# A change to a kernel

A Trainium2 kernel in Tile for eight cores. Each change is traced through the code before it is run; then its result is given, and at the end why.

## The inputs

From the reference program:

~~~python
kernel_name = 'mk_prb_d1_jaxref_r8_2254c7'
~~~

The reference program's inputs, by name, type and shape, before any split over the cores:

~~~text
L0_attn_x: bfloat16 [2, 1024, 512]
L0_attn_wq_a: bfloat16 [192, 512]
L0_attn_q_norm_w: bfloat16 [192]
L0_attn_wq_b: bfloat16 [6144, 192]
L0_attn_wkv_a: bfloat16 [128, 512]
L0_attn_kv_norm_w: bfloat16 [64]
L0_attn_wkv_b: bfloat16 [8192, 64]
L0_attn_wo: bfloat16 [512, 4096]
L0_ffn_w12: bfloat16 [1024, 512]
L0_ffn_b12: bfloat16 [1024]
L0_ffn_w3: bfloat16 [512, 512]
L0_ffn_b3: bfloat16 [512]
~~~

## The kernel

This version passes the check below.

~~~python
from collections import deque
import numpy as np
import ml_dtypes
import concourse.bass as bass
from concourse import mybir
BF = mybir.dt.bfloat16
F16 = mybir.dt.float16
F32 = mybir.dt.float32
AF = mybir.ActivationFunctionType
ALU = mybir.AluOpType
ET = mybir.EngineType
G8 = [list(range(8))]
C8 = ("core_a", "core_b", "hbm")
def input_shard_spec():
    return {
        "L0_attn_x": ("core_a", None, None),
        "L0_attn_wq_b": (C8, None),
        "L0_attn_wkv_b": (C8, None),
        "L0_attn_wo": (None, C8),
        "L0_ffn_w12": (C8, None),
        "L0_ffn_w3": (C8, None),
    }
def _tables():
    bf = ml_dtypes.bfloat16
    ident = np.eye(128, dtype=np.float32)
    perm = np.zeros((128, 128), np.float32)
    for hh in range(2):
        for i in range(32):
            for two in range(2):
                perm[hh * 64 + 2 * i + two, hh * 64 + two * 32 + i] = 1
    swap = np.zeros((128, 128), np.float32)
    swap[np.arange(128) ^ 32, np.arange(128)] = 1
    const = np.concatenate([ident, perm, swap], axis=1).astype(bf)
    freqs = (1.0 / 10000.0 ** (np.arange(0, 64, 2, dtype=np.float32) / np.float32(64))).astype(np.float32)
    tabk = np.zeros((4, 128, 128), np.float32)
    tabq = np.zeros((4, 128, 512), np.float32)
    mask = np.zeros((4, 128, 128), np.float32)
    p = np.arange(128)
    for j in range(4):
        tok = 4 * np.arange(256) + j
        ang = (tok[None, :].astype(np.float32) * freqs[p % 32][:, None]).astype(np.float32)
        sign = np.where((p % 64) < 32, -1.0, 1.0)[:, None]
        tabq[j, :, 0:256] = np.cos(ang)
        tabq[j, :, 256:512] = np.sin(ang) * sign
        for i in range(2):
            t = (512 * i + 4 * p + j)[:, None].astype(np.float32)
            a = (t * freqs[None, :]).astype(np.float32)
            tabk[j, :, 32 * i:32 * i + 32] = np.cos(a)
            tabk[j, :, 64 + 32 * i:96 + 32 * i] = np.sin(a)
        key = 4 * (p % 32) + p // 32
        ok = (key[:, None] <= (4 * np.arange(32) + j)[None, :]).astype(np.float32)
        mask[j] = np.tile(ok, (1, 4))
    col = np.arange(1024)
    tok = 128 * (col // 128) + 4 * (col % 32) + (col % 128) // 32
    thr = np.zeros((4, 128, 32), np.float32)
    for j in range(4):
        thr[j] = 128 * (np.arange(32) % 8)[None, :] + (4 * (p % 32) + j)[:, None]
    return const, tabk, tabq.astype(np.float16), mask.astype(bf), tok.astype(np.float32)[None, :], thr
def kernel(tc, ins, outs):
    nc = tc.nc
    out = outs[0]
    x = ins["L0_attn_x"]
    const_np, tabk_np, tabq_np, mask_np, tok_np, thr_np = _tables()
    const_d = nc.inline_tensor(const_np, name="const_tab")
    tabk_d = nc.inline_tensor(tabk_np, name="ropek_tab")
    tabq_d = nc.inline_tensor(tabq_np, name="ropeq_tab")
    tok_d = nc.inline_tensor(tok_np, name="tok_tab")
    thr_d = nc.inline_tensor(thr_np, name="thr_tab")
    mask_d = nc.inline_tensor(mask_np, name="mask_tab")
    with (
        tc.sbuf_pool(name="sb", bufs=1) as sb,
        tc.sbuf_pool(name="wk", bufs=2) as wk,
        tc.sbuf_pool(name="pt", bufs=6) as pt,
        tc.psum_pool(name="ps", bufs=1) as ps,
    ):
        def S_tile(shape, dt, name):
            return ps.tile(shape, dt, tag="S", bufs=3, name=name)
        def M_tile(shape, dt, name):
            return ps.tile(shape, dt, tag="M", bufs=2, name=name)
        W1all = sb.tile([128, 2, 8, 512], BF, name="W1all")
        kall = sb.tile([128, 8, 256], BF, name="kall")
        fall = sb.tile([128, 8, 768], BF, name="fall")
        oall = sb.tile([128, 8, 2, 512], BF, name="oall")
        og = sb.tile([128, 8 * 1026], BF, name="og")
        ogr = sb.tile([128, 8, 1024], BF, name="redo_og")
        def row(ap):
            return ap.rearrange("j p f -> p (j f)")
        cst = sb.tile([128, 384], BF, name="cst")
        wqn = sb.tile([128, 4, 192], BF, name="wqn")
        wkvb = sb.tile([128, 8, 64], BF, name="wkvb")
        wqp = sb.tile([64, 4, 192], BF, name="wqp")
        wkva = sb.tile([128, 512], BF, name="wkva")
        wqa = sb.tile([96, 2, 512], BF, name="wqa")
        w12 = sb.tile([128, 512], BF, name="w12")
        w3 = sb.tile([64, 512], BF, name="w3")
        xq = sb.tile([128, 2, 512], BF, name="xq")
        tabk = sb.tile([128, 128], F32, name="tabk")
        tabq = sb.tile([128, 512], F16, name="tabq")
        mask = sb.tile([128, 128], BF, name="mask")
        wo = sb.tile([128, 4, 512], BF, name="wo")
        kvw = sb.tile([128, 64], BF, name="kvw")
        b3 = sb.tile([128, 512], BF, name="b3")
        qnw_b = sb.tile([96, 2], BF, name="qnw_b")
        b12_b = sb.tile([128, 8], BF, name="b12_b")
        wqb = ins["L0_attn_wq_b"].rearrange("(h d) k -> d h k", h=4)
        man = tc.manual_schedule(engines={ET.PE, ET.Activation, ET.DVE, ET.Pool, ET.SP})
        col = tc.collective(replica_groups=G8, shared_outs=[W1all[:], kall[:], fall[:], oall[:], og[:], ogr[:]], sems=11, stream="w")
        ident, perm_p, perm_s = cst[:, 0:128], cst[:, 128:256], cst[:, 256:384]
        epsq = sb.tile([128, 2], F32, name="epsq")
        wd = sb.tile([128, 512], BF, name="wd")
        Cv = sb.tile([128, 8, 65], BF, name="Cv")
        def rstd_of(dst, var, eps, mul, n):
            nc.scalar.activation(out=dst, in_=var, func=AF.Abs_reciprocal_sqrt, scale=mul, bias=epsq[:, eps:eps + 1])
        with man, col as cc:
            j_sp = nc.sync.partition_id() % 4
            b_dve = nc.vector.partition_id() // 4
            nc.gpsimd.memset(wd[:], 0.0)
            nc.gpsimd.memset(epsq[:, 0:1], 1e-5)
            nc.gpsimd.memset(epsq[:, 1:2], 1e-6)
            nc.gpsimd.memset(Cv[:, :, 64:65], 1.0)
            xs = x[0].rearrange("(i p j) h -> p i j h", p=128, j=4)
            nc.scalar.dma_start(out=cst[:], in_=const_d[:, :])
            nc.scalar.dma_start(out=wkva[:], in_=ins["L0_attn_wkv_a"][:, :])
            nc.scalar.preload_act_table_set("abs_reciprocal_sqrt_and_small")
            for i in range(2):
                nc.sync.dma_start(out=xq[:, i:i + 1, :], in_=xs[:, i:i + 1, bass.ds(j_sp, 1), :].rearrange("p i j h -> p i (j h)"))
            nc.sync.dma_start(out=wqa[:], in_=ins["L0_attn_wq_a"].rearrange("(k p) h -> p k h", p=96))
            nc.sync.dma_start(out=wqp[:], in_=wqb[128:192])
            nc.sync.dma_start(out=wqn[:], in_=wqb[0:128])
            nc.sync.dma_start(out=wkvb[:], in_=ins["L0_attn_wkv_b"].rearrange("(h d) c -> d h c", d=128))
            nc.sync.dma_start(out=tabk[:], in_=row(tabk_d[bass.ds(j_sp, 1), :, :]))
            nc.sync.dma_start(out=kvw[:], in_=ins["L0_attn_kv_norm_w"].rearrange("(o c) -> o c", o=1).to_broadcast([128, 64]))
            nc.sync.dma_start(out=qnw_b[:], in_=ins["L0_attn_q_norm_w"].rearrange("(k p) -> p k", p=96))
            nc.sync.dma_start(out=wo[:], in_=ins["L0_attn_wo"].rearrange("(n p) d -> p n d", p=128))
            def loads_behind_w1():
                nc.gpsimd.memset(tabq[0:1, 0:1], 0.0)
                nc.sync.dma_start(out=tabq[:], in_=row(tabq_d[bass.ds(j_sp, 1), :, :]))
                nc.sync.dma_start(out=w12[:], in_=ins["L0_ffn_w12"][:, :])
                nc.sync.dma_start(out=w3[:], in_=ins["L0_ffn_w3"][:, :])
            def loads_behind_k():
                nc.gpsimd.memset(mask[0:1, 0:1], 0.0)
                nc.sync.dma_start(out=mask[:], in_=row(mask_d[bass.ds(j_sp, 1), :, :]))
                nc.sync.dma_start(out=b12_b[:], in_=ins["L0_ffn_b12"].rearrange("(r p) -> p r", p=128))
                nc.sync.dma_start(out=b3[:], in_=ins["L0_ffn_b3"].rearrange("(o c) -> o c", o=1).to_broadcast([128, 512]))
            s_w1, s_k, s_f, s_o, s_g = cc.sems[0:3], cc.sems[3], cc.sems[4], cc.sems[5], cc.sems[6:11]
            def send(dst, src, sem):
                inc = cc.remote_dma_broadcast_einops(dst, src, remote_sem=sem, repeat="R p f -> S p R f")
                cc.wait_inc(sem, inc, acquire=[dst])
            def bank(tag, shape, dt, name):
                return ps.tile(shape, dt, tag=tag, bufs=1, name=name)
            wps = bank("pv1", [128, 512], F32, "wps")
            def spin(n, w=512):
                for _ in range(n):
                    nc.tensor.matmul(wps[:, 0:w], wd[:, 0:128], wd[:, 0:w], start=True, stop=True)
            spin(3)
            wkvaT = sb.tile([128, 4, 128], BF, name="wkvaT")
            pst = S_tile([128, 4, 128], BF, "wkvaT_ps")
            for kc in range(4):
                nc.tensor.transpose(pst[:, kc, :], wkva[:, 128 * kc:128 * kc + 128], ident)
            nc.scalar.copy(out=wkvaT[:], in_=pst[:])
            spin(2)
            wqaT = sb.tile([128, 4, 192], BF, name="wqaT")
            pst = bank("acc", [128, 4, 192], BF, "wqaT_ps")
            for kc in range(4):
                for kh in range(2):
                    nc.tensor.transpose(pst[:, kc, 96 * kh:96 * kh + 96], wqa[:, kh, 128 * kc:128 * kc + 128], ident[0:96, 0:96])
            st = sb.tile([128, 2, 6], F32, name="st")
            mv = sb.tile([128, 2, 2], F32, name="mv")
            for i in range(2):
                nc.vector.bn_stats(out=st[:, i, :], in_=xq[:, i, :])
            for i in range(2):
                nc.vector.bn_aggr(out=mv[:, i, :], in_=st[:, i, :])
            W1 = sb.tile([96, 2, 2, 2, 128], BF, name="W1")
            peps = S_tile([96, 2, 2, 2, 64], BF, "pe_ps")
            for h in range(4):
                for kh in range(2):
                    nc.tensor.transpose(peps[:, h // 2, kh, h % 2, :], wqp[:, h, 96 * kh:96 * kh + 96], perm_p[0:64, 0:64])
            rs = sb.tile([128, 2], F32, name="rs")
            rstd_of(rs[:], mv[:, :, 1], 0, 1.0, 2)
            nc.scalar.copy(out=wqaT[:], in_=pst[:])
            xn = sb.tile([128, 2, 512], BF, name="xn")
            for i in range(2):
                nc.vector.tensor_scalar(out=xn[:, i, :], in0=xq[:, i, :], scalar1=mv[:, i, 0:1], scalar2=rs[:, i:i + 1],
                                        op0=ALU.subtract, op1=ALU.mult)
            nc.vector.tensor_copy(out=W1[:, 0, 1], in_=peps[:, 0].rearrange("a k h c -> a k (h c)"))
            send(W1all[0:96, 0, :, 256:512], W1[:, 0, 1].rearrange("a k c -> a (k c)"), s_w1[0])
            spin(1)
            xT = sb.tile([128, 4, 256], BF, name="xT")
            for i in range(2):
                px = M_tile([128, 4, 128], BF, "xT_ps")
                for kc in range(4):
                    nc.tensor.transpose(px[:, kc, :], xn[:, i, 128 * kc:128 * kc + 128], ident)
                if i == 0:
                    nc.scalar.copy(out=xT[:, :, 0:128], in_=px[:])
                else:
                    nc.vector.tensor_copy(out=xT[:, :, 128:256], in_=px[:])
            kvps = [bank(tag, [128, 2, 64], F32, "kv_ps") for tag in ("pv0", "acc")]
            for part in range(2):
                for i in range(2):
                    for kc in range(4):
                        nc.tensor.matmul(kvps[part][:, i, :], xT[:, kc, 128 * i:128 * i + 128], wkvaT[:, kc, 64 * part:64 * part + 64],
                                         start=kc == 0, stop=kc == 3)
            qcps = S_tile([96, 2, 2, 2, 64], F32, "qc_ps")
            for p in range(2):
                for kh in range(2):
                    for hh in range(2):
                        h = 2 * p + hh
                        nc.tensor.matmul(qcps[:, p, kh, 1 - hh, :], wqn[:, h, 96 * kh:96 * kh + 96], wkvb[:, 2 * h, :],
                                         start=True, stop=True)
            nc.vector.tensor_copy(out=W1[:, :, 0].rearrange("a p k c -> a p (k c)"), in_=qcps[:].rearrange("a p k h c -> a p (k h c)"))
            send(W1all[0:96, 0, :, 0:256], W1[:, 0, 0].rearrange("a k c -> a (k c)"), s_w1[1])
            loads_behind_w1()
            qaps = [alloc([128, 192], F32, "qa_ps") for alloc in (S_tile, M_tile)]
            for i in range(2):
                for kc in range(4):
                    nc.tensor.matmul(qaps[i][:], xT[:, kc, 128 * i:128 * i + 128], wqaT[:, kc, :], start=kc == 0, stop=kc == 3)
            ssq = sb.tile([128, 4], F32, name="ssq")
            junk = sb.tile([128, 192], F32, name="junk")
            for i in range(2):
                nc.scalar.activation(out=junk[:, 0:64], in_=kvps[0][:, i, :], func=AF.Square, scale=64.0 ** -0.5,
                                     accum_out=ssq[:, i:i + 1])
            for i in range(2):
                nc.scalar.activation(out=junk[:], in_=qaps[i][:], func=AF.Square, scale=192.0 ** -0.5,
                                     accum_out=ssq[:, 2 + i:3 + i])
            krs = sb.tile([128, 4], F32, name="krs")
            rstd_of(krs[:], ssq[:], 1, 1.0, 4)
            kcat = sb.tile([128, 2, 128], BF, name="kcat")
            kpay = sb.tile([128, 256], BF, name="kpay")
            pe = kvps[1][:].rearrange("p i (f two) -> p two i f", two=2)
            rt = sb.tile([128, 2, 2, 2, 32], F32, name="rt")
            for t in range(2):
                tab = tabk[:, 64 * t:64 * t + 64].rearrange("p (i f) -> p i f", i=2)
                for two in range(2):
                    nc.vector.tensor_tensor(out=rt[:, t, two], in0=pe[:, two], in1=tab, op=ALU.mult)
            nc.vector.tensor_tensor(out=kcat[:, :, 0:32], in0=rt[:, 0, 0], in1=rt[:, 1, 1], op=ALU.subtract)
            nc.vector.tensor_tensor(out=kcat[:, :, 32:64], in0=rt[:, 1, 0], in1=rt[:, 0, 1], op=ALU.add)
            kTps = S_tile([128, 256], BF, "kT_ps")
            for i in range(2):
                nc.vector.scalar_tensor_tensor(out=kcat[:, i, 64:128], in0=kvps[0][:, i, :], scalar=krs[:, i:i + 1], in1=kvw[:],
                                               op0=ALU.mult, op1=ALU.mult)
            woT = sb.tile([128, 4, 512], BF, name="woT")
            wops = [bank(("pv1", "acc")[hp], [128, 2, 512], BF, "wo_ps") for hp in range(2)]
            def wo_trans(hp):
                for hh in range(2):
                    h = 2 * hp + hh
                    for nb in range(4):
                        nc.tensor.transpose(wops[hp][:, hh, 128 * nb:128 * nb + 128], wo[:, nb, 128 * h:128 * h + 128], ident)
            wo_trans(0)
            wo_trans(1)
            for i in range(2):
                nc.tensor.transpose(kTps[:, 128 * i:128 * i + 128], kcat[:, i, :], ident)
            qan = sb.tile([128, 2, 192], BF, name="qan")
            for i in range(2):
                nc.scalar.activation(out=qan[:, i, :], in_=qaps[i][:], func=AF.Copy, scale=krs[:, 2 + i:3 + i])
            nc.scalar.preload_act_table_set("exp_and_others")
            nc.vector.tensor_copy(out=kpay[:], in_=kTps[:])
            send(kall[:], kpay[:], s_k)
            loads_behind_k()
            qnw = sb.tile([96, 2], F32, name="qnw")
            nc.vector.tensor_copy(out=qnw[:], in_=qnw_b[:])
            qaT = sb.tile([96, 2, 256], BF, name="qaT")
            qTps = [alloc([96, 256], BF, "qT_ps") for alloc in (S_tile, M_tile)]
            for kh in range(2):
                for i in range(2):
                    nc.tensor.transpose(qTps[kh][:, 128 * i:128 * i + 128], qan[:, i, 96 * kh:96 * kh + 96], ident)
            for kh in range(2):
                nc.vector.tensor_scalar(out=qaT[:, kh, :], in0=qTps[kh][:], scalar1=qnw[:, kh:kh + 1], scalar2=None, op0=ALU.mult)
            nc.vector.tensor_copy(out=W1[:, 1, 1], in_=peps[:, 1].rearrange("a k h c -> a k (h c)"))
            send(W1all[0:96, 1], W1[:, 1].rearrange("a t k c -> a (t k c)"), s_w1[2])
            nc.vector.tensor_copy(out=woT[:, 2:4, :], in_=wops[1][:])
            QA_all = sb.tile([128, 4, 8, 4, 32], BF, name="QA_all")
            QB_all = sb.tile([128, 4, 8, 4, 32], BF, name="QB_all")
            QAs = [QA_all[:, sp] for sp in range(4)]
            QBs = [QB_all[:, sp] for sp in range(4)]
            cosq = [tabq[:, 128 * tb:128 * tb + 128].unsqueeze(1).to_broadcast([128, 4, 128]) for tb in range(2)]
            sinq = [tabq[:, 256 + 128 * tb:384 + 128 * tb].unsqueeze(1).to_broadcast([128, 4, 128]) for tb in range(2)]
            def qp_mm(sp, tb, ty, alloc):
                p, u = sp // 2, sp % 2
                pq = alloc([128, 4, 128], F32, f"q{ty}_ps")
                for rr in range(4):
                    for kh in range(2):
                        nc.tensor.matmul(pq[:, rr, :], W1all[0:96, p, 4 * u + rr, ty * 256 + kh * 128:ty * 256 + kh * 128 + 128],
                                         qaT[:, kh, 128 * tb:128 * tb + 128], start=kh == 0, stop=kh == 1)
                return pq
            def qv(t, lo, tb):
                return t[lo:lo + 64, 4 * tb:4 * tb + 4].rearrange("p g h m -> p h g m")
            def sv(t, lo):
                return t[lo:lo + 64].rearrange("p h (g m) -> p h g m", m=32)
            def qc_evict(sp, tb, pqc):
                nc.scalar.copy(out=qv(QBs[sp], 0, tb), in_=sv(pqc, 0))
                nc.vector.tensor_copy(out=qv(QAs[sp], 64, tb), in_=sv(pqc, 64))
            def rope_cos(raw, tb, eng):
                t1 = wk.tile([128, 4, 128], BF, tag="t1", bufs=6, name="t1")
                eng.tensor_tensor(out=t1[:], in0=raw, in1=cosq[tb], op=ALU.mult)
                return t1
            def rope_sin(swp, tb):
                t2 = wk.tile([128, 4, 128], BF, tag="t2", name="t2")
                nc.vector.tensor_tensor(out=t2[:], in0=swp, in1=sinq[tb], op=ALU.mult)
                return t2
            def rope_add(sp, tb, t1, t2):
                nc.vector.tensor_tensor(out=qv(QAs[sp], 0, tb), in0=sv(t1, 0), in1=sv(t2, 0), op=ALU.add)
                nc.gpsimd.tensor_tensor(out=qv(QBs[sp], 64, tb), in0=sv(t1, 64), in1=sv(t2, 64), op=ALU.add)
                ready_q.add((tb, sp))
            def qproj_pe(sp, tb, pq=None):
                if pq is None:
                    pq = qp_mm(sp, tb, 1, E_tile)
                raw = wk.tile([128, 4, 128], BF, tag="raw", bufs=4, name="raw")
                if tb:
                    nc.scalar.copy(out=raw[:], in_=pq[:])
                else:
                    nc.vector.tensor_copy(out=raw[:], in_=pq[:])
                t1 = rope_cos(raw[:], tb, nc.gpsimd)
                swp = wk.tile([128, 4, 128], BF, tag="swp", bufs=4, name="swp")
                for a in range(4):
                    b = a ^ 1
                    nc.sync.dma_start(out=swp[32 * a:32 * a + 32], in_=raw[32 * b:32 * b + 32])
                push(0, lambda: rope_add(sp, tb, t1, rope_sin(swp[:], tb)), at=now[0] + (6 if now[0] < 8 else 12))
            def qproj_c(sp, tb, pq=None):
                qc_evict(sp, tb, pq or qp_mm(sp, tb, 0, E_tile))
            ready_q = set()
            fillers = deque()
            now = [0]
            def push(cost, fn, *args, at=0, ready=lambda: True, front=False):
                (fillers.appendleft if front else fillers.append)((at, cost, lambda: fn(*args), ready))
            def next_filler(step, credit):
                for f in fillers:
                    if f[0] <= step and (f[1] == 0 or credit > 0) and f[3]():
                        fillers.remove(f)
                        return f
                return None
            n_early = [0]
            def E_tile(shape, dt, name):
                n_early[0] += 1
                if n_early[0] % 3 == 0 and now[0] < 33:
                    return bank("acc", shape, dt, name)
                return M_tile(shape, dt, name)
            KA = sb.tile([128, 8, 4, 32], BF, name="KA")
            KB = sb.tile([128, 8, 4, 32], BF, name="KB")
            def k_select(K, flip):
                for lo, hi in (((0, 128),) if not flip else ((0, 64), (64, 128))):
                    src = (lo + 64 * flip) % 128
                    nc.vector.tensor_copy(out=K[lo:hi].rearrange("p k j m -> p j k m"),
                                          in_=kall[src:src + hi - lo, bass.ds(b_dve * 4, 4), :].rearrange("p j (k m) -> p j k m", m=32))
            pqe = qp_mm(0, 1, 1, M_tile)
            pqc = qp_mm(0, 1, 0, S_tile)
            raw = wk.tile([128, 4, 128], BF, tag="raw", bufs=4, name="raw")
            nc.scalar.copy(out=raw[:], in_=pqe[:])
            sw = bank("pv0", [128, 4, 128], F32, "sw_ps")
            nc.tensor.matmul(sw[:], perm_s, raw[:].rearrange("p r f -> p (r f)"), start=True, stop=True)
            nc.scalar.copy(out=qv(QAs[0], 64, 1), in_=sv(pqc, 64))
            nc.scalar.copy(out=qv(QBs[0], 0, 1), in_=sv(pqc, 0))
            t1 = rope_cos(raw[:], 1, nc.vector)
            t2 = rope_sin(sw[:], 1)
            k_select(KA, 0)
            rope_add(0, 1, t1, t2)
            k_select(KB, 1)
            fpay = sb.tile([128, 768], BF, name="fpay")
            pq1 = [qp_mm(1, 1, 1, M_tile), qp_mm(1, 1, 0, M_tile)]
            pst = bank("pv0", [128, 768], BF, "f_ps")
            for kc in range(4):
                nc.tensor.transpose(pst[:, 128 * kc:128 * kc + 128], w12[:, 128 * kc:128 * kc + 128], ident)
            for mc in range(4):
                nc.tensor.transpose(pst[:, 512 + 64 * mc:576 + 64 * mc], w3[:, 128 * mc:128 * mc + 128], ident[0:64, 0:64])
            nc.vector.tensor_copy(out=fpay[:], in_=pst[:])
            KAf = KA[:].rearrange("p k j m -> p k (j m)")
            KBf = KB[:].rearrange("p k j m -> p k (j m)")
            def values():
                cps = bank("acc", [128, 8, 64], BF, "c_ps")
                for k in range(8):
                    nc.tensor.transpose(cps[:, k, :], KBf[0:64, k, :], ident[0:64, 0:64])
                nc.vector.tensor_copy(out=Cv[:, :, 0:64], in_=cps[:])
            opay = sb.tile([128, 2, 512], BF, name="opay")
            def wo_absorb(p):
                pso = E_tile([128, 512], F32, "ov_ps")
                for hh in range(2):
                    h = 2 * p + hh
                    nc.tensor.matmul(pso[64 * hh:64 * hh + 64, :], wkvb[:, 2 * h + 1, :], woT[:, h, :], start=True, stop=True)
                nc.vector.tensor_copy(out=opay[:, p, :], in_=pso[:])
            def send_outs():
                send(oall[:].rearrange("p r a f -> p r (a f)"), opay[:].rearrange("p a f -> p (a f)"), s_o)
            b12 = sb.tile([128, 8], F32, name="b12")
            b12h = sb.tile([128, 8], F32, name="b12h")
            xb = sb.tile([128, 2, 512], F32, name="xb")
            x4 = sb.tile([128, 4, 256], BF, name="x4")
            osb = sb.tile([128, 1026], BF, name="osb")
            rall = sb.tile([128, 2, 8, 4], F32, name="rall")
            scale = 1.0 / float(np.sqrt(np.float32(192.0)))
            def bias_prep():
                nc.gpsimd.tensor_copy(out=b12[:], in_=b12_b[:])
                nc.gpsimd.tensor_scalar(out=b12h[:], in0=b12_b[:], scalar1=0.5, scalar2=None, op0=ALU.mult)
            def small_prep():
                for i in range(2):
                    nc.gpsimd.tensor_tensor(out=xb[:, i, :], in0=xq[:, i, :], in1=b3[:], op=ALU.add)
            def ffn1(m):
                pf = E_tile([128, 2, 256], F32, "f12_ps")
                for t in range(2):
                    for kc in range(4):
                        nc.tensor.matmul(pf[:, t, :], fall[:, 4 * t + m, 128 * kc:128 * kc + 128], xT[:, kc, :],
                                         start=kc == 0, stop=kc == 3)
                th = wk.tile([128, 256], F32, tag="th", bufs=4, name="th")
                a = wk.tile([128, 256], F32, tag="fa", name="fa")
                v = wk.tile([128, 256], F32, tag="fv", bufs=3, name="fv")
                nc.scalar.activation(out=th[:], in_=pf[:, 0, :], func=AF.Tanh, scale=0.5, bias=b12h[:, m:m + 1])
                nc.vector.tensor_scalar(out=a[:], in0=pf[:, 0, :], scalar1=b12[:, m:m + 1], scalar2=0.5, op0=ALU.add, op1=ALU.mult)
                nc.vector.scalar_tensor_tensor(out=v[:], in0=pf[:, 1, :], scalar=b12[:, 4 + m:5 + m], in1=a[:], op0=ALU.add, op1=ALU.mult)
                nc.gpsimd.tensor_tensor(out=th[:], in0=th[:], in1=v[:], op=ALU.mult)
                nc.gpsimd.tensor_tensor(out=x4[:, m, :], in0=th[:], in1=v[:], op=ALU.add)
            accs = {}
            def halves(tb):
                return [(0, 512)] if tb == 1 else [(0, 256), (256, 512)]
            parts = {}
            def accumulate(tb, lhs, rhs, only=None):
                if tb not in accs:
                    accs[tb] = [ps.tile([128, hi - lo], F32, tag=("acc", "M")[n], bufs=n + 1, name=f"acc{tb}{n}")
                                for n, (lo, hi) in enumerate(halves(tb))]
                for n, (lo, hi) in enumerate(halves(tb)):
                    if only in (None, n):
                        k = parts[tb, n] = parts.get((tb, n), 0) + 1
                        for c in range(4):
                            nc.tensor.matmul(accs[tb][n][:], lhs(c), rhs(c, lo, hi), start=k == 1 and c == 0,
                                             stop=k == 5 and c == 3, skip_group_check=True)
                        if k == 5:
                            push(0, ship, tb, n)
            def ffn2(tb, only=None):
                accumulate(tb, lambda c: x4[:, c, 128 * tb:128 * tb + 128],
                           lambda c, lo, hi: fall[:, lo // 64:hi // 64, 512 + 64 * c:576 + 64 * c], only)
            OTs, shipped = {}, []
            def otrans(tb, sp, On):
                tp = (S_tile if now[0] > n_steps else M_tile)([128, 4, 128], BF, "oT_ps")
                for g in range(4):
                    nc.tensor.transpose(tp[:, g, :], On[:, g, :], ident)
                OT = wk.tile([128, 4, 4, 32], BF, tag="OT", bufs=5, name="OT")
                src = tp[:].rearrange("p g (h m) -> p h g m", h=4)
                if tb == 0 and sp == 2:
                    nc.scalar.copy(out=OT[:], in_=src)
                else:
                    nc.vector.tensor_copy(out=OT[:], in_=src)
                OTs[tb, sp] = OT
                if tb == 0 and sp == 3:
                    check_rows()
                if tb:
                    push(1050, oproj, 1, sp, at=max(now[0] + 2, 38))
                elif sp == 0:
                    push(525, oproj, 0, 0, 0, at=now[0] + 2, ready=lambda: 0 in accs)
            def oproj(tb, sp, only=None):
                p, u = sp // 2, sp % 2
                OT = OTs[tb, sp]
                accumulate(tb, lambda h: OT[:, h].rearrange("p g m -> p (g m)"),
                           lambda h, lo, hi: oall[:, 4 * u + h, p, lo:hi], only)
            ov = out.rearrange("b (i p j) h -> i p b j h", p=128, j=4)
            def ship(tb, n):
                lo, hi = halves(tb)[n]
                w = hi - lo
                base = 512 * (1 - tb) + lo
                pw = w + 2 * n
                part = osb[:, base:base + pw]
                got = og[:, 8 * base:8 * (base + pw)].rearrange("p (r f) -> p r f", r=8)
                nc.vector.tensor_tensor(out=part[:, 0:w], in0=accs[tb][n][:], in1=xb[:, tb, lo:hi], op=ALU.add)
                cuts = [0, 64, 128] if n else [0, 128]
                for k, (a, e) in enumerate(zip(cuts, cuts[1:])):
                    send(got[a:e], part[a:e], s_g[0 if tb else 1 + n + k])
                    for b in range(2):
                        eng = nc.scalar if b and tb == 0 else nc.sync
                        eng.dma_start(out=ov[tb][a:e, b, :, lo:hi], in_=got[a:e, 4 * b:4 * b + 4, 0:w])
                shipped.extend([tb, now[0] + 2])
            def check_rows():
                ok = wk.tile([128, 64], F32, tag="ok", name="ok")
                rflat = rall[:].rearrange("p a b c -> p (a b c)")
                nc.vector.tensor_scalar(out=ok[:], in0=rflat, scalar1=1e-30, scalar2=None, op0=ALU.is_ge)
                nc.vector.scalar_tensor_tensor(out=ok[:], in0=rflat, scalar=1e25, in1=ok[:], op0=ALU.is_le, op1=ALU.mult)
                nc.vector.tensor_reduce(out=osb[:, 1024:1025], in_=ok[:], axis=mybir.AxisListType.X, op=ALU.min)
                nc.vector.memset(osb[:, 1025:1026], 0.0)
            def redo_flag():
                got = og[:, 8 * 768:8 * 1026].rearrange("p (r f) -> p r f", r=8)
                lo = sb.tile([128, 2], BF, name="lo")
                nc.vector.tensor_reduce(out=lo[:, 0:1], in_=got[:, :, 256], axis=mybir.AxisListType.X, op=ALU.min)
                fp = S_tile([1, 1], F32, "flag_ps")
                nc.tensor.matmul(fp[:], lo[:, 0:1], Cv[:, 0, 64:65], start=True, stop=True)
                flag = sb.tile([1, 1], mybir.dt.int32, name="flag")
                nc.vector.tensor_scalar(out=flag[:], in0=fp[:], scalar1=127.5, scalar2=None, op0=ALU.is_lt)
                return nc.values_load(flag[0:1, 0:1], min_val=0, max_val=1)
            def redo_with_row_max():
                tok = sb.tile([128, 1024], F32, name="tok")
                thr = sb.tile([128, 32], F32, name="thr")
                nc.sync.dma_start(out=tok[:], in_=tok_d[:, :].to_broadcast([128, 1024]))
                nc.sync.dma_start(out=thr[:], in_=row(thr_d[bass.ds(j_sp, 1), :, :]))
                OT_all = W1all[:, 0].rearrange("p r (a f) -> p (r a) f", f=128)
                Pm = W1all[:, 1, 0:2, :].rearrange("p r f -> p (r f)")
                PT = W1all[:, 1, 2:4, :].rearrange("p r (a f) -> p (r a) f", f=128)
                qt = [sb.tile([128, 128], BF, name=f"redo_q{s}") for s in range(2)]
                sm = sb.tile([128, 1024], F32, name="redo_s")
                Onr = sb.tile([128, 128], BF, name="redo_on")
                col = sb.tile([128, 4], F32, name="redo_col")
                with tc.For_i(0, 32, 1) as it:
                    for s in range(2):
                        Qf = (QA_all, QB_all)[s][:].rearrange("p a g h m -> p (a g) (h m)")
                        nc.vector.tensor_copy(out=qt[s][:], in_=Qf[:, bass.ds(it, 1), :].rearrange("p o f -> p (o f)"))
                        nc.vector.tensor_scalar(out=sm[:], in0=tok[:], scalar1=thr[:, bass.ds(it, 1)], scalar2=-3e38,
                                                op0=ALU.is_gt, op1=ALU.mult)
                        for hf in range(2):
                            sp_ = S_tile([128, 512], F32, "rs_ps")
                            nc.tensor.matmul(sp_[:], qt[s][:], (KAf, KBf)[s][:, 4 * hf:4 * hf + 4, :], start=True, stop=True)
                            part = sm[:, 512 * hf:512 * hf + 512]
                            nc.vector.tensor_tensor(out=part, in0=sp_[:], in1=part, op=ALU.add)
                        nc.vector.tensor_reduce(out=col[:, 0:1], in_=sm[:], axis=mybir.AxisListType.X, op=ALU.max)
                        nc.vector.tensor_scalar(out=col[:, 1:2], in0=col[:, 0:1], scalar1=-scale, scalar2=None, op0=ALU.mult)
                        nc.scalar.activation(out=Pm, in_=sm[:], func=AF.Exp, scale=scale, bias=col[:, 1:2],
                                             accum_out=col[:, 2:3])
                        tp = M_tile([128, 8, 128], BF, "rt_ps")
                        for k in range(8):
                            nc.tensor.transpose(tp[:, k, :], Pm[:, 128 * k:128 * k + 128], ident)
                        nc.vector.tensor_copy(out=PT, in_=tp[:])
                        po = bank("pv0", [128, 64], F32, "ro_ps")
                        for k in range(8):
                            nc.tensor.matmul(po[:], PT[:, k, :], Cv[:, k, 0:64], start=k == 0, stop=k == 7)
                        nc.vector.reciprocal(out=col[:, 3:4], in_=col[:, 2:3])
                        nc.vector.tensor_scalar(out=Onr[:, 64 * s:64 * s + 64], in0=po[:], scalar1=col[:, 3:4], scalar2=None,
                                                op0=ALU.mult)
                    to = bank("pv1", [128, 128], BF, "rot_ps")
                    nc.tensor.transpose(to[:], Onr[:], ident)
                    nc.vector.tensor_copy(out=OT_all[:, bass.ds(it, 1), :].rearrange("p o f -> p (o f)"), in_=to[:])
                osr = sb.tile([128, 1024], BF, name="redo_os")
                OTv = OT_all.rearrange("p (a g) (h m) -> p a g h m", a=4, h=4)
                for tb in range(2):
                    acc = bank("acc", [128, 512], F32, "ra_ps")
                    for mc in range(4):
                        nc.tensor.matmul(acc[:], x4[:, mc, 128 * tb:128 * tb + 128], fall[:, :, 512 + 64 * mc:576 + 64 * mc],
                                         start=mc == 0, stop=False)
                    for sp in range(4):
                        for h in range(4):
                            OTc = wk.tile([128, 4, 32], BF, tag="OTc", name="OTc")
                            nc.vector.tensor_copy(out=OTc[:], in_=OTv[:, sp, 4 * tb:4 * tb + 4, h, :])
                            nc.tensor.matmul(acc[:], OTc[:].rearrange("p g m -> p (g m)"), oall[:, 4 * (sp % 2) + h, sp // 2, :],
                                             start=False, stop=sp == 3 and h == 3)
                    nc.vector.tensor_tensor(out=osr[:, 512 * tb:512 * tb + 512], in0=acc[:], in1=xb[:, tb, :], op=ALU.add)
                send(ogr[:], osr[:], s_g[4])
                for tb in range(2):
                    for b in range(2):
                        nc.sync.dma_start(out=ov[tb][:, b], in_=ogr[:, 4 * b:4 * b + 4, 512 * tb:512 * tb + 512])
            def chunk_list(tb):
                o = 4 * tb
                diag = [[(s, o + g, o + g) for g in range(4)] for s in (0, 1)]
                row = [[[(s, k, o + g) for g in range(4)] for k in range(o)] for s in (0, 1)]
                misc = [[(s, o, o + 1), (s, o, o + 2), (s, o, o + 3), (s, o + 2, o + 3)] for s in (0, 1)]
                mix = [(s, o + 1, o + g) for s in (0, 1) for g in (2, 3)]
                if not tb:
                    return [diag[0], misc[0], mix, diag[1], misc[1]], [1, 0, 2, 3, 4]
                ch = [diag[0], row[0][0], row[0][1], row[0][2], diag[1], row[1][0], row[1][1], mix, row[1][2],
                      misc[0], row[0][3], misc[1], row[1][3]]
                return ch, [1, 2, 3, 5, 6, 7, 8, 9, 10, 0, 11, 12, 4]
            steps, pvseq = [], []
            for tb in (1, 0):
                for sp in range(4):
                    ch, order = chunk_list(tb)
                    first = len(steps)
                    steps += [(tb, sp, c, ch[c]) for c in range(len(ch))]
                    pvseq += [first + c for c in order]
            Ptiles, pvt, Ons, masks = {}, {}, {}, deque()
            def emit_S(n):
                tb, sp, c, ch = steps[n]
                Q = (QAs[sp], QBs[sp])
                dg = (0, 4) if tb else (0, 3)
                sps = S_tile([128, 512], F32, "s_ps")
                i = 0
                while i < 4:
                    e = i
                    while e < 3 and ch[e + 1][:2] == ch[i][:2] and ch[e + 1][2] == ch[e][2] + 1:
                        e += 1
                    s, k, g0 = ch[i]
                    w = e - i + 1
                    nc.tensor.matmul(sps[:, 128 * i:128 * (i + w)], (KAf, KBf)[s][:, k, :],
                                     Q[s][:, g0:g0 + w].rearrange("p g h m -> p (g h m)"), start=True, stop=True)
                    i = e + 1
                P = pt.tile([128, 4, 128], BF, tag="Pd" if c in dg else "P", bufs=5 if c in dg else 6, name="P")
                nc.scalar.activation(out=P[:].rearrange("p u f -> p (u f)"), in_=sps[:], func=AF.Exp, scale=scale)
                if c in dg:
                    masks.append((n + 2, P, nc.vector if tb or c else nc.gpsimd))
                Ptiles[n] = P
            def emit_PV(n):
                tb, sp, c, ch = steps[n]
                if (tb, sp) not in pvt:
                    pvt[tb, sp] = [ps.tile([128, 512], F32, tag=f"pv{s}", bufs=1, name=f"pv{s}") for s in range(2)]
                    pvt[tb, sp].append([0, 0])
                total = sum(1 for t in steps if t[0] == tb and t[1] == sp for (s, k, g) in t[3] if s == 0)
                P = Ptiles.pop(n)
                for i, (s, k, g) in enumerate(ch):
                    cnt = pvt[tb, sp][2]
                    gg = g % 4
                    nc.tensor.matmul(pvt[tb, sp][s][:, gg * 65:gg * 65 + 65], P[:, i, :], Cv[:, k, :],
                                     start=cnt[s] == 0, stop=cnt[s] == total - 1, skip_group_check=True)
                    cnt[s] += 1
                    if cnt[s] == total:
                        if (tb, sp) not in Ons:
                            Ons[tb, sp] = wk.tile([128, 4, 128], BF, tag="On", name="On")
                        On = Ons[tb, sp]
                        pvv = pvt[tb, sp][s][:, 0:260].rearrange("p (g c) -> p g c", c=65)
                        rv = rall[:, tb, 2 * sp + s, :]
                        nc.vector.reciprocal(out=rv, in_=pvv[:, :, 64])
                        nc.vector.tensor_tensor(out=On[:, :, 64 * s:64 * s + 64], in0=pvv[:, :, 0:64],
                                                in1=rv.unsqueeze(2).to_broadcast([128, 4, 64]), op=ALU.mult)
                        if cnt[1 - s] == total:
                            after_set(tb, sp, On)
            def after_set(tb, sp, On):
                push(300 * (tb or sp != 2), otrans, tb, sp, On, at=now[0] + 3 + tb, front=True)
                if tb == 1 and sp == 2:
                    push(1050, ffn2, 1, at=now[0] + 2)
                if tb == 1 and sp == 3:
                    push(525, ffn2, 0, 0, ready=lambda: 1 in shipped and now[0] >= shipped[1])
            def wo_evict():
                nc.vector.tensor_copy(out=woT[:, 0:2, :], in_=wops[0][:])
            qproj_pe(1, 1, pq1[0])
            nc.scalar.copy(out=qv(QBs[1], 0, 1), in_=sv(pq1[1], 0))
            push(0, values, at=1)
            push(0, lambda: nc.vector.tensor_copy(out=qv(QAs[1], 64, 1), in_=sv(pq1[1], 64)), at=3)
            push(0, wo_evict, at=4)
            def send_ffn():
                nc.vector.tensor_copy(out=fpay[0:1, 0:1], in_=fpay[0:1, 0:1])
                send(fall[:], fpay[:], s_f)
            push(0, send_ffn, at=4)
            push(530, qproj_pe, 2, 1, at=5)
            push(530, wo_absorb, 0, at=6)
            push(530, wo_absorb, 1, at=8)
            push(0, send_outs, at=13)
            push(530, qproj_c, 2, 1, at=8)
            push(0, bias_prep, at=12)
            for sp, tb, at in ((3, 1, 10), (0, 0, 14)):
                push(530, qproj_pe, sp, tb, at=at)
                push(530, qproj_c, sp, tb, at=at)
            for m in range(4):
                push(1050, ffn1, m, at=16 + 2 * m)
            for sp in (1, 2, 3):
                push(530, qproj_pe, sp, 0, at=20)
                push(530, qproj_c, sp, 0, at=20)
            push(0, small_prep, at=30)
            credit = -800
            n_steps = len(steps)
            for i in range(n_steps + 4):
                now[0] = i
                if i < n_steps:
                    assert steps[i][:2] in ready_q
                    emit_S(i)
                if i >= 4:
                    emit_PV(pvseq[i - 4])
                if masks and masks[0][0] <= i:
                    _, P, eng = masks.popleft()
                    eng.tensor_tensor(out=P[:], in0=P[:], in1=mask[:].unsqueeze(1).to_broadcast([128, 4, 128]), op=ALU.mult)
                credit = min(credit + 305, 900)
                while True:
                    f = next_filler(i, credit if i <= n_steps else 0)
                    if f is None:
                        break
                    credit -= f[1]
                    f[2]()
            assert parts == {(1, 0): 5, (0, 0): 2} and [f[1] for f in fillers] == [300]
            oproj(0, 1, 0)
            ffn2(0, 1)
            fillers.pop()[2]()
            oproj(0, 2, 0)
            oproj(0, 3, 0)
            fillers.pop()[2]()
            for sp in range(4):
                oproj(0, sp, 1)
            fillers.pop()[2]()
            redo = redo_flag()
            with tc.If(redo):
                redo_with_row_max()
~~~

## The check

Each version is built for the chip and then run in the instruction-level simulator with its race detector on. The run must end, and the outputs must be finite and agree with the reference within bounds. A version can fail by a data race, a semaphore race, a deadlock, NaN or inf, wrong values, a read of memory that it has not written, or a refusal by the build. The simulator fills memory that was never written with NaN and refuses most reads of bytes that still belong to an earlier tile. Tile gives a tile its slot at its first write; tiles of one tag take their slots in the order in which the code first writes them, while other ready work may be reordered; a deadlock over slots is found when the kernel is built. The race detector takes semaphore waits and drains, with what follows from them, as order. Queue order serves between TensorE's matmuls and transposes, except in the row-tile case below; on another engine it does not order a compute instruction's write after an earlier compute instruction's read, whatever the distance. It also counts as data races, when nothing orders them, two engines on one PSUM bank and 32-partition quadrant, reads included; two matmuls from different row tiles of one tiling mode into one bank and quadrant; and two Pool instructions in which different Q7 cores both read or both write the same 16 partitions, the cores being counted from each operand's start partition. A wait on an engine's compute instruction covers its earlier compute instructions. Most reads of SBUF or PSUM bytes last written under another tensor's name are refused, padding included.

## Change 1, to the kernel above

~~~diff
--- before.py
+++ after.py
@@ -232,6 +232,8 @@
                 tab = tabk[:, 64 * t:64 * t + 64].rearrange("p (i f) -> p i f", i=2)
                 for two in range(2):
                     nc.vector.tensor_tensor(out=rt[:, t, two], in0=pe[:, two], in1=tab, op=ALU.mult)
+            qnw = sb.tile([96, 2], F32, name="qnw")
+            nc.vector.tensor_copy(out=qnw[:], in_=qnw_b[:])
             nc.vector.tensor_tensor(out=kcat[:, :, 0:32], in0=rt[:, 0, 0], in1=rt[:, 1, 1], op=ALU.subtract)
             nc.vector.tensor_tensor(out=kcat[:, :, 32:64], in0=rt[:, 1, 0], in1=rt[:, 0, 1], op=ALU.add)
             kTps = S_tile([128, 256], BF, "kT_ps")
@@ -256,8 +258,6 @@
             nc.vector.tensor_copy(out=kpay[:], in_=kTps[:])
             send(kall[:], kpay[:], s_k)
             loads_behind_k()
-            qnw = sb.tile([96, 2], F32, name="qnw")
-            nc.vector.tensor_copy(out=qnw[:], in_=qnw_b[:])
             qaT = sb.tile([96, 2, 256], BF, name="qaT")
             qTps = [alloc([96, 256], BF, "qT_ps") for alloc in (S_tile, M_tile)]
             for kh in range(2):
@@ -274,12 +274,15 @@
             QBs = [QB_all[:, sp] for sp in range(4)]
             cosq = [tabq[:, 128 * tb:128 * tb + 128].unsqueeze(1).to_broadcast([128, 4, 128]) for tb in range(2)]
             sinq = [tabq[:, 256 + 128 * tb:384 + 128 * tb].unsqueeze(1).to_broadcast([128, 4, 128]) for tb in range(2)]
-            def qp_mm(sp, tb, ty, alloc):
+            def qp_mm(sp, tb, ty, alloc, swap=False):
                 p, u = sp // 2, sp % 2
                 pq = alloc([128, 4, 128], F32, f"q{ty}_ps")
                 for rr in range(4):
                     for kh in range(2):
-                        nc.tensor.matmul(pq[:, rr, :], W1all[0:96, p, 4 * u + rr, ty * 256 + kh * 128:ty * 256 + kh * 128 + 128],
+                        w = W1all[0:96, p, 4 * u + rr, ty * 256 + kh * 128:ty * 256 + kh * 128 + 128]
+                        if swap:
+                            w = w.rearrange("a (h t f) -> a h t f", h=2, t=2)[:, :, ::-1, :]
+                        nc.tensor.matmul(pq[:, rr, :], w,
                                          qaT[:, kh, 128 * tb:128 * tb + 128], start=kh == 0, stop=kh == 1)
                 return pq
             def qv(t, lo, tb):
@@ -341,16 +344,13 @@
                     src = (lo + 64 * flip) % 128
                     nc.vector.tensor_copy(out=K[lo:hi].rearrange("p k j m -> p j k m"),
                                           in_=kall[src:src + hi - lo, bass.ds(b_dve * 4, 4), :].rearrange("p j (k m) -> p j k m", m=32))
+            sw = qp_mm(0, 1, 1, lambda sh, dt, nm: bank("pv0", sh, dt, nm), swap=True)
             pqe = qp_mm(0, 1, 1, M_tile)
             pqc = qp_mm(0, 1, 0, S_tile)
-            raw = wk.tile([128, 4, 128], BF, tag="raw", bufs=4, name="raw")
-            nc.scalar.copy(out=raw[:], in_=pqe[:])
-            sw = bank("pv0", [128, 4, 128], F32, "sw_ps")
-            nc.tensor.matmul(sw[:], perm_s, raw[:].rearrange("p r f -> p (r f)"), start=True, stop=True)
             nc.scalar.copy(out=qv(QAs[0], 64, 1), in_=sv(pqc, 64))
             nc.scalar.copy(out=qv(QBs[0], 0, 1), in_=sv(pqc, 0))
-            t1 = rope_cos(raw[:], 1, nc.vector)
             t2 = rope_sin(sw[:], 1)
+            t1 = rope_cos(pqe[:], 1, nc.vector)
             k_select(KA, 0)
             rope_add(0, 1, t1, t2)
             k_select(KB, 1)
~~~

### Trace

**Step 1. Hunks in order.**
- Hunk 1: `qnw` and its DVE `tensor_copy` from `qnw_b` move up, between the four K-rope multiplies and the `kcat` subtract. Buffers: `qnw` [96,2] F32, `qnw_b` [96,2] BF.
- Hunk 2: the same two lines leave their old place after `loads_behind_k()`.
- Hunk 3: `qp_mm` gains `swap`; the stationary slice of `W1all` is then viewed as [96,2,2,32] with the third axis reversed.
- Hunk 4: `sw` becomes an eight-matmul product in bank `pv0`, issued before `pqe` (tag M) and `pqc` (tag S). One `raw` tile, its ScalarE copy and the `perm_s` matmul are removed. `t2` now precedes `t1`, and `t1` reads `pqe` in PSUM.

**Step 2. Moved `qnw`.** Is `qnw_b` written before the earlier read? Its writer is `nc.sync.dma_start(out=qnw_b[:], ...)`, in the initial SP list, ahead of `wo` and ahead of both `loads_behind_*` functions. The [96,2] load covers all bytes the copy reads, and Tile adds the wait for the DMA. That DMA depends on no DVE instruction, so DVE may stall there but cannot form a cycle. The consumer, `scalar1=qnw[:, kh:kh + 1]`, still comes later. `qnw` keeps its name and its single allocation; an earlier first write in `sb` takes no slot from another name. DVE neighbours are the `rt` multiplies and the `kcat` subtract, on unrelated bytes.

**Step 3. Index algebra of the swap.** The old matmul used `swap[np.arange(128) ^ 32, np.arange(128)] = 1`. With `lhsT.T @ rhs`, output partition p received raw[p ^ 32]. The new stationary column c is 64h + 32t + f, and `[:, :, ::-1, :]` replaces t by 1-t, which is c ^ 32.
- First trip, h=0,t=0,f=0: column 0 takes weight column 32; 0^32 = 32.
- Middle, h=0,t=1,f=31: column 63 takes 31; 63^32 = 31.
- Last, h=1,t=1,f=31: column 127 takes 95; 127^32 = 95.

The values agree, and they are now unrounded FP32 rather than a permuted BF16 copy. `t1` also loses one rounding. Numerical error can only shrink slightly.

**Step 4. Which weights.** For `sp=0`, p=0 and u=0; rr runs 0,1,2,3 over ranks 0..3, with kh 0 and 1. For ty=1 the columns are 256..383 and 384..511. Are these bytes present? They are the destination of `send(W1all[0:96, 0, :, 256:512], ...)` on `s_w1[0]`, whose `cc.wait_inc(sem, inc, acquire=[dst])` precedes the new reads in program order, just as it precedes the `pqe` reads. The view stays inside the same 128 columns: start 32, steps 64, -32, 1, lowest element 0 and highest 127. Nothing outside the received region is touched.

**Step 5. Legality of the stationary operand.** Partition dimension 96 starts at 0 and steps one row, satisfying the rule that partitions come from dim 0. The free dims are 2×2×32 = 128 columns, and they do not merge, because the steps are 64, -32 and 1. The Trainium skill's SBUF page describes an operand as a start address with step/count pairs in a 4-D layout, so three free dims fit that description. Is a negative step admissible? The Trainium skill's TensorE page gives the fast-weight-load column step as ranging from -1,023 to 1,024 elements, so negative steps are expressible. It describes four 32-column chunks; how codegen treats chunks starting at 32, 0, 96, 64 is not stated. No printed line shows whether the slicing helper accepts `::-1` or what the matmul builder checks in a four-dimensional `lhsT`. This remains the main uncertainty, but no rule on hand is violated. The output `pq[:, rr, :]` has 128 partitions and 128 columns, matching 128 stationary columns and a [96,128] moving operand.

**Step 6. Bank pv0.** `sw` is [128,4,128] F32, 2048 bytes, exactly one bank. The previous `pv0` tile is `kvps[0]`, read by the ScalarE Square activations and the DVE `scalar_tensor_tensor` into `kcat`; all are earlier, and `kcat` feeds the K payload. The release waits on both readers. The next tenant is `f_ps`, first written after `sw`; it needs `rope_sin(sw[:], 1)` to finish. On PE, `f_ps` follows both `pq1` products. No two engines share the bank while both access it.

Accumulation: each rr group opens with `start=kh == 0` and closes before the next opens. A later start clears bits in the bank but not data, and the completed columns are never added to again.

**Step 7. Tag M slots.** Two banks. First writes run `xT_ps` twice, `qaps[1]`, `qTps[1]`, `pqe`, `pq1[0]`, `pq1[1]`. `pqe` takes the bank not held by `qTps[1]`; `pq1[0]` takes the one freed by the `qaT` scaling; `pq1[1]` needs `pqe` released. Earlier, that release came from the ScalarE copy; now it comes from DVE `rope_cos(pqe[:], 1, nc.vector)`. Can PE and DVE block each other? PE order is sw, pqe, pqc, pq1[0], pq1[1], f_ps. DVE order is t2 (needs sw), t1 (needs pqe). Both needed products precede `pq1[1]` on PE, so the chain ends. `tabq` comes from an SP load gated only by a Pool memset after the earlier W1 send, not by these matmuls.

Could DVE's read of `pqe` collide with ScalarE? The only ScalarE reader of `pqe` was removed; ScalarE now reads `pqc`, in an S bank.

**Step 8. Tag S.** `pqc` has the same place in the S sequence: wkvaT, pe, qc, qa, kT, qT, then `pqc`. The late `peps[:, 1]` copy on DVE precedes it in the code. No S count changes.

**Step 9. DVE operands.** `t1` takes one PSUM F32 tensor and one SBUF F16 broadcast, so the limit of one PSUM tensor input holds; `t2` has the same form. Outputs are BF16 in SBUF, all partitions starting at 0. GpSimd never gets `pqe`, because `rope_cos` is passed `nc.vector`; the Pool half of `rope_add` reads only SBUF `t1` and `t2`, after Tile's semaphores.

**Step 10. Removed waits.** What did the ScalarE `raw` copy order besides `raw`? It waited for `pqe`, and the PE permutation waited for it. Following ScalarE copies read `pqc` and carry their own PE wait. Removing one allocation from `raw` (4 buffers) only leaves more room; the next `raw`, in `qproj_pe(1, 1, pq1[0])`, writes the whole tile before its DMA and `t1` reads. The `t1`/`t2` swap uses distinct tags, and `rope_add` still gets both by name.

**Step 11. Weighing.** No certain fault appears. The riskiest new access is the reversed stationary view; Step 3 closes its values and Step 4 its bytes, while its acceptance rests on the operand description and the negative step range in Step 5. The slot change on M is closed by the PE and DVE orders in Step 7. The forecast is a pass, with a build refusal of the reversed weight view as the leading alternative.

Verdict before the run: it passes the check (chance of passing: 77 in 100).

### Result

The version was refused by the build.

~~~text
AssertionError: matmul: the stationary operand (lhsT) lowers to [[8192, 96], [64, 2], [-32, 2], [1, 32]], which must be a [K, M] pattern with exactly one free dimension (got 4 dims including the partition dim); slice or rearrange lhsT so its free dims merge (the compiler back end: "RHS AP can only have one free dimension")
~~~

## Trying a fix

Step 5 left open what the matmul builder checks in the reversed `lhsT`. The message answers it: `[64, 2], [-32, 2], [1, 32]` are the h, t and f dims that step found unmergeable; 8192 is the row of `W1all`, 96 the partitions. A stationary operand needs one free dim, so the exchanged columns must first lie contiguously in SBUF.

~~~diff
--- before.py
+++ after.py
@@ -277,4 +277,11 @@
             def qp_mm(sp, tb, ty, alloc, swap=False):
                 p, u = sp // 2, sp % 2
+                ws = [wk.tile([128, 4, 128], BF, tag="raw", bufs=4, name="wsw") for _ in range(2 if swap else 0)]
+                for kh in range(len(ws)):
+                    c0 = ty * 256 + kh * 128
+                    wdst = ws[kh][0:96].rearrange("a r (h t f) -> a t r h f", h=2, t=2)
+                    wsrc = W1all[0:96, p, 4 * u:4 * u + 4, c0:c0 + 128].rearrange("a r (h t f) -> a t r h f", h=2, t=2)
+                    for t in range(2):
+                        nc.vector.tensor_copy(out=wdst[:, t], in_=wsrc[:, 1 - t])
                 pq = alloc([128, 4, 128], F32, f"q{ty}_ps")
                 for rr in range(4):
@@ -282,5 +289,5 @@
                         w = W1all[0:96, p, 4 * u + rr, ty * 256 + kh * 128:ty * 256 + kh * 128 + 128]
                         if swap:
-                            w = w.rearrange("a (h t f) -> a h t f", h=2, t=2)[:, :, ::-1, :]
+                            w = ws[kh][0:96, rr, :]
                         nc.tensor.matmul(pq[:, rr, :], w,
                                          qaT[:, kh, 128 * tb:128 * tb + 128], start=kh == 0, stop=kh == 1)
~~~

Each stationary slice is now 128 contiguous columns, and four DVE copies place column c ^ 32 at c. They wait for the first W1 receipt, which no later DVE work feeds, so no cycle appears. The two tiles use the four existing `raw` slots, 1024 bytes each, so SBUF does not grow; the fifth tile of the tag waits for the `sw` matmuls. The copies have three free dims, as `k_select` has. A pass is likely; a further refusal hidden behind this one is the main risk. Chance of passing: 86 in 100.

The patched version passed the check.

The run confirms the forecast: the build accepts the gathered weights, and no fault was hidden behind the refusal in the checked version, which was not run on a chip. The patch cures the fault for the check. The message asks for one free dimension, not for contiguous columns; contiguity is this patch's way of meeting it. It keeps the direct swapped product and the removal of the `perm_s` matmul. It gives up reading those weights straight from `W1all`: `sw` now waits for four DVE copies, which take two `raw` slots.

## Why change 1 failed

The deciding rule, that a stationary operand is a [K, M] pattern with exactly one free dimension, comes from the message, which also quotes the compiler back end. The 4-D operand layout of the Trainium skill's SBUF page is the general encoding and does not lift this narrower rule. Before the change, `qp_mm` passed a plain slice of `W1all`, and `perm_s`, a contiguous slice of `cst`, did the half swap.

On a chip. The build refuses this version, so no program exists and nothing reaches a chip.

The trace in hindsight. Step 5 went wrong. It said that the free dims "do not merge", and still found that "three free dims fit that description" by applying the general 4-D operand layout to a matmul's weights. It also leaned on the fast-weight-load column step, a range for a single step between columns that says nothing of several free dims. The step did name the builder's check as the main uncertainty, and Step 11 named a refusal of this view as the leading alternative, but the forecast was still a pass.

The printed code gave a strong hint: the other stationary matmul operands reduce to one free dim, such as `wqn[:, h, 96 * kh:96 * kh + 96]` and `P[:, i, :]`. In the redo path, `OTc[:].rearrange("p g m -> p (g m)")` flattens a copied tile before it is used as weights. `ffn2` gives its multi-dim pattern, `fall[:, lo // 64:hi // 64, ...]`, to the moving operand. The exact rule is printed only in the message.

Step 3's index algebra holds, and the patched version keeps that column exchange. Step 6's 2048 bytes for `sw` hold too. The runs showed no second fault.

To carry over. When a change puts a rearranged or reversed view in the `lhsT` place of a matmul, compute its steps and counts and check that all free dims merge into one. Outside DoubleRow, a permuted weight view that does not merge is refused, whatever its values.
